# A change to a kernel

A Trainium2 kernel in raw Bass. Each change is traced through the code before it is run; then its result is given, and at the end why.

## The inputs

From the reference program:

~~~python
kernel_name = 'mk_gnn_resnorm_d4_gnn_r16_e42ae9'
~~~

The reference program's inputs, by name, type and shape:

~~~text
x: float32 [6250, 128]
src: int32 [100000]
dst: int32 [100000]
edge_attr_4: float32 [100000, 4]
edge_attr_8: float32 [100000, 8]
node_vec1: float32 [6250, 1]
L0_gnn_w_lin1_s: float32 [32, 32]
L0_gnn_w_lin1_v: float32 [32, 32]
L0_gnn_fc_w1: float32 [8, 64]
L0_gnn_fc_w2: float32 [64, 128]
L0_gnn_w_lin2_s: float32 [64, 32]
L0_gnn_w_lin2_v: float32 [64, 32]
L1_gnn_W0: float32 [128, 256]
L1_gnn_b0: float32 [256]
L1_gnn_W1: float32 [256, 256]
L1_gnn_b1: float32 [256]
L1_gnn_W2: float32 [256, 256]
L1_gnn_b2: float32 [256]
L1_gnn_W3: float32 [256, 128]
L1_gnn_b3: float32 [128]
L1_gnn_a0: float32 [1]
L1_gnn_a1: float32 [1]
L1_gnn_a2: float32 [1]
L1_gnn_g0: float32 [256]
L1_gnn_beta0: float32 [256]
L1_gnn_g1: float32 [256]
L1_gnn_beta1: float32 [256]
L1_gnn_g2: float32 [256]
L1_gnn_beta2: float32 [256]
L2_gnn_W_self: float32 [128, 128]
L2_gnn_b_self: float32 [128]
L2_gnn_W_neigh: float32 [128, 128]
L2_gnn_b_neigh: float32 [128]
L3_gnn_W_src: float32 [128, 128]
L3_gnn_W_dst: float32 [128, 128]
L3_gnn_att_src: float32 [2, 64]
L3_gnn_att_dst: float32 [2, 64]
L3_gnn_bias: float32 [128]
L3_gnn_prelu_w: float32 [128]
~~~

## The kernel

This version passes the check below. Parts that the changes do not touch are left out, as marked.

~~~python
import numpy as np
import concourse.bass as bass
from concourse import mybir
from contextlib import ExitStack
F32 = mybir.dt.float32
I32 = mybir.dt.int32
F16 = mybir.dt.float16
U32 = mybir.dt.uint32
ALU = mybir.AluOpType
ACT = mybir.ActivationFunctionType
AX = mybir.AxisListType
P = 128
N = 6250
E = 100000
D = 128
HID = 256
MUL = 32
NT = -(-N // P)
NB = NT + 1
# ... lines 20 to 23 left out
G8 = 8
NG = 104
RING = 4
NCH = NG * G8
assert NCH >= (TC * P + NB * (P - 1)) // P
SCG = TC // G8
REST = TC - SCG * G8
PW = 136
EV, SRC, LO = 128, 131, 132
# ... lines 33 to 37 left out
NEG = -1.0e38
SEGT = 5
NSEG = NB // SEGT
HEADS, CH = 2, 64
# ... lines 42 to 44 left out
        self.sem, self.n = sem, 0
class Steps:
    def __init__(self, eng, count):
        self.eng, self.c, self.turn, self.per, self.k = eng, count, None, 0, 0
    def loop(self, turn, per):
        self.turn, self.per, self.k = turn, per, 0
# ... lines 51 to 53 left out
        self.turn = None
# ... lines 55 to 63 left out
    def wait(self, but=0):
        self.eng.wait_ge(self.c.sem, self.reached() - but)
class Chip:
    def __init__(self, nc, ctx):
        self.nc, self.ctx = nc, ctx
        sb = self.sb
        self.ps = ctx.enter_context(nc.psum_tensor("ps", [P, 8, 512], F32))
        self.ident = sb("ident", [P, P])
        self.ones = sb("ones", [P, P])
        self.upper = sb("upper", [P, P])
# ... lines 74 to 79 stand in the diff
        self.rstd = sb("rstd", [P, NB])
        self.dinv = sb("dinv", [P, NB])
        self.idx = {k: sb(f"index_{k}", [P, NCH], I32) for k in ("dst", "src")}
        self.lo = {k: sb(f"place_{k}", [P, NCH]) for k in ("dst", "src")}
        self.bin_of = {k: sb(f"bin_of_{k}", [1, NCH], I32) for k in ("dst", "src")}
        self.rows = sb("rows", [P, 2, G8, GW])
# ... lines 86 to 88 left out
        sem = self.sem
        self.ready = sem("constants_ready")
        self.held = sem("held")
        self.dve = sem("dve_step")
# ... lines 93 to 95 left out
        self.store = sem("store_done")
# ... lines 97 to 102 left out
    def sb(self, name, shape, dt=F32):
        return self.ctx.enter_context(self.nc.sbuf_tensor(name, shape, dt))
    def sem(self, name):
        return Count(self.ctx.enter_context(self.nc.semaphore(name)))
# ... lines 107 to 109 left out
def tiles(ap, n, width):
    return ap.rearrange("(n p) f -> p n f", p=P)
def setup(c, A, s):
    nc = c.nc
    with nc.Block() as block:
        @block.gpsimd
        def _(pool):
# ... lines 117 to 121 left out
            pool.affine_select(out=c.ident[:, :], in_=c.ident[:, :], compare_op=ALU.not_equal, fill=1.0,
                               base=0, pattern=[[-1, P]], channel_multiplier=1)
            pool.affine_select(out=c.upper[:, :], in_=c.upper[:, :], compare_op=ALU.is_ge, fill=1.0,
                               base=0, pattern=[[-1, P]], channel_multiplier=1)
            pool.iota(c.iota[:, :], pattern=[[1, P]], base=0, channel_multiplier=0,
                      allow_small_or_imprecise_dtypes=True)
# ... lines 128 to 133 stand in the diff
        def _(dve):
            st = Steps(dve, c.dve)
            st(dve.memset(s.key["dst"][:, :], PADKEY))
# ... lines 137 to 149 left out
        def _(sp):
            sp.wait_ge(c.dve.sem, 2)
            for k in ("dst", "src"):
                sp.dma_start(s.key[k][:, 0:TC - 1], A[k + "_main"]).then_inc(s.keys_loaded.sem, 16)
                sp.dma_start(s.key[k][0:TAIL, TC - 1:TC], A[k + "_tail"]).then_inc(s.keys_loaded.sem, 16)
            sp.wait_ge(s.keys_loaded.sem, 64)
# ... lines 156 to 158 left out
    key, binf, lof, pos, base = s.key[k], s.binf, s.lof[k], s.pos[k], s.base[k]
    masks, runs = (s.mask, s.mask2), (s.run, s.run2)
    st = Steps(dve, c.dve)
# ... lines 162 to 190 left out
    half = NCH // 2
    for i, bank in enumerate((banks[3], banks[0])):
# ... lines 193 to 212 left out
    to, each = (s.pos_i, NCH) if k == "dst" else (pos, 1024)
# ... lines 214 to 221 left out
    half = NCH // 2
    for i, bank in enumerate((banks[3], banks[0])):
        last = pe.matmul(c.ps[0:1, bank, 0:half], c.ones[0:NT, 0:1], s.past[0:NT, i * half:(i + 1) * half],
                         start=True, stop=True)
# ... lines 226 to 230 left out
    st = Steps(dve, c.dve)
# ... lines 232 to 238 left out
        def _(dve):
            sort_dve(c, s, dve, "dst", (4, 5, 6, 7))
            fields(c, s, dve, "src", "dst", s.fld[:, :, 4], s.fld[:, :, 5])
        @block.tensor
        def _(pe):
            sort_pe(c, s, pe, (4, 5, 6, 7))
# ... lines 245 to 253 left out
        def _(act):
            width = 2 * G8 * PW
            view = s.dst_rows.rearrange("(p j) w -> p (j w)", p=P)
            src = c.pay[:, :, :, :].rearrange("p h g w -> p (h g w)")
            with act.Fori(0, NG // 2) as i:
                act.dma_start(view[:, bass.ds(i * width, width)], src).then_inc(s.prefilled.sem, 16)
# ... lines 260 to 263 left out
def groups(eng, total, body, ahead=0, per=2):
# ... lines 265 to 277 left out
def after(i, h, by=1, per=2):
# ... lines 279 to 283 left out
def at(q, per, start, n):
    if isinstance(q, int):
        return slice(q * per + start, q * per + start + n)
    return bass.ds(q * per + start, n)
# ... lines 288 to 335 left out
            st(dve.tensor_copy(s.run[:, :], s.key["dst"][:, :])).wait()
            st(dve.scalar_tensor_tensor(s.run[:, :], s.run[:, :], float(PADKEY), s.run[:, :], ALU.is_lt, ALU.mult)).wait()
            st(dve.scalar_tensor_tensor(s.vsrc, s.run[:, :], 256.0, s.lof["src"], ALU.mult, ALU.add)).wait()
# ... lines 339 to 387 left out
        def _(dve):
            st = Steps(dve, c.dve)
            st(dve.tensor_copy(s.kept_place, s.pos["src"]))
            st(dve.tensor_copy(s.kept_value, s.vsrc))
def split_src(c, s, dve):
    st = Steps(dve, c.dve)
# ... lines 394 to 401 left out
    v, st = c.nc.vector, Steps(dve, c.dve)
# ... lines 403 to 406 left out
    st(v.tensor_scalar(c.lo["src"][:, :], s.sum_i, -1.0, None, ALU.add)).wait()
    st(v.scalar_tensor_tensor(c.idx["src"][:, :], s.sums[:, 0, :], 4.0, s.sums[:, 1, :], ALU.mult, ALU.add))
def load_bins(c, eng, k, q):
    _, vals = c.nc.values_load_multi_w_load_instructions(
        c.bin_of[k][0:1, at(q, G8, 0, G8)], engines=[eng], min_val=0, max_val=NB - 1,
        skip_runtime_bounds_check_because="the sort makes them from 0 to NB - 1")
    return vals
# ... lines 414 to 416 left out
def add_chunk(c, dve, q, j, bin_, width, product):
    dve.wait_ge(c.mm.sem, q * G8 + (c.mm.n + j + 1))
    if not (first(q) and j == 0):
        dve.wait_ge(c.added.sem, q * G8 + (c.added.n + j))
    to = c.acc[:, bass.ds(bin_, 1), 0:width]
    c.nc.vector.tensor_tensor(to, to, product, ALU.add).then_inc(c.added.sem, 1)
# ... lines 423 to 470 left out
        def _(pool):
            def ready(q):
                c.hold(pool, c.idx_ready, c.idx_ready.n + q + 1)
                if q >= RING:
                    c.hold(pool, m.prod, m.prod.n + 2 * (q - RING + 1))
            gather(c, pool, "dst", table, lambda q, j: rows_of(q % RING)[:, j, :], ready)
# ... lines 477 to 552 left out
def gather(c, pool, k, table, to, ready, size=G8, per=RING):
    for q in range(NCH // size):
        ready(q)
        for j in range(size):
            t = q * size + j
            pool.indirect_dma_start(to(q, j), None, table,
# ... lines 559 to 564 stand in the diff
    if r < 2:
        return c.rows[:, r, j, 0:used]
# ... lines 567 to 579 stand in the diff
        def _(act):
            def value(q, r, j):
# ... lines 582 to 585 left out
                for i in range(2):
                    last = nc.scalar.activation(s.row_val[:, z, i, :], s.row_hot[:, z, :], ACT.Copy,
                                                scale=s.columns[:, 2 + i, at(q, per, n0 + j, 1)])
                last.then_inc(m.valued.sem, 1)
# ... lines 590 to 595 stand in the diff
                act.wait_ge(m.placed.sem, m.placed.n + NG * per)
                for i in range(2):
                    for b in range(2):
                        last = nc.scalar.activation(s.sums[:, i, b * half:(b + 1) * half],
                                                    c.ps[:, 4 + 2 * i + b, 0:half], ACT.Copy)
                last.then_inc(m.evicted.sem, 1)
        @block.gpsimd
        def _(pool):
            def ready(q):
                if q >= 2 * RING:
                    c.hold(pool, c.mm, c.mm.n + (q - 2 * RING + 1) * half_group)
            to = lambda q, j: row_of(c, s, q // 2 % RING, (q % 2) * half_group + j, used)[:, 0:width]
            gather(c, pool, k, table, to, ready, half_group, 2 * RING)
        @block.vector
        def _(dve):
            if before:
                before(dve)
            def column(q, r, j):
# ... lines 614 to 618 left out
                nc.vector.tensor_scalar(s.row_hot[:, z, :], s.narrow, s.columns[:, 0, at(q, per, n0 + j, 1)], None,
                                        ALU.is_equal).then_inc(m.column.sem, 1)
            def hot(i, r):
                q = RING * i + r
# ... lines 623 to 637 stand in the diff
        def _(pe):
            def place(t, r, opens=False, ends=False):
                pe.wait_ge(m.valued.sem, t + (m.valued.n + 1))
                for i in range(2):
                    for b in range(2):
# ... lines 643 to 650 stand in the diff
                        landed = c.gathered[2 * r + j // half_group]
                        pe.wait_ge(landed.sem, i * (16 * half_group) + (landed.n + 16 * half_group))
                    if not (first(q) and j < ahead):
                        pe.wait_ge(c.added.sem, q * G8 + (c.added.n + j - ahead + 1))
# ... lines 655 to 659 left out
            written_out(NG, product, RING)
# ... lines 661 to 667 stand in the diff
        m.evicted.n += last_
def node_product(c, s, feed, parts, part_width, products, steps, take):
# ... lines 670 to 737 left out
def one(k):
    return slice(k, k + 1) if isinstance(k, int) else bass.ds(k, 1)
def stats(c, s, st, k, ap):
    c.hold(st.eng, st.c, st.reached())
    return c.nc.vector.bn_stats(s.st6[:, one(k), :].rearrange("p a b -> p (a b)"), ap)
def moments(c, s, dve, width):
    v, st = c.nc.vector, Steps(dve, c.dve)
# ... lines 745 to 759 left out
def root(c, s, to, src, bias, width=None):
# ... lines 761 to 764 left out
        def _(act):
            if width:
                act.wait_ge(m.moments.sem, m.moments.n + 1)
            nc.scalar.activation(to, src, ACT.Sqrt, bias=bias).then_inc(m.rooted.sem, 1)
# ... lines 769 to 778 left out
def normalise(c, s, self_term=False, clear=False, table=None, out=None):
# ... lines 780 to 812 left out
def write_table(c, src, table, width):
    nc = c.nc
    with nc.Block() as block:
        @block.sync
        def _(sp):
            for g in range(NSEG):
                sp.dma_start(tiles(table, NB, width)[:, g * SEGT:(g + 1) * SEGT, :], seg(src, g)).then_inc(c.store.sem, 16)
            sp.wait_ge(c.store.sem, c.store.n + 16 * NSEG)
    c.store.n += 16 * NSEG
# ... lines 822 to 825 left out
        def _(dve):
            Steps(dve, c.dve)(nc.vector.memset(c.acc[:, :, :], value))
CUTS = (0, 8, 16, 24, 32, 40, 45, NT)
NCUT = len(CUTS) - 1
ROOT_GUESS = float(0x5f3759df)
def cut_of(k):
    g = max(i for i in range(NCUT) if CUTS[i] <= k)
    return g, k - CUTS[g]
# ... lines 834 to 838 left out
    n, of = CUTS[g + 1] - CUTS[g] - late, CUTS[g] - CUTS[g - 1]
    return range(CUTS[g - 1] + (i - late) * of // n, CUTS[g - 1] + (i - late + 1) * of // n)
def turn_tiles(c, s, pe, of, parts, weights, width, slots, apart=False):
    m = s.m
    def turn(k):
        if k >= 2:
            pe.wait_ge(m.back.sem, m.back.n + k - 1)
        for a in range(parts):
            last = pe.transpose(c.ps[:, k % 2, a * P:(a + 1) * P], of(k)[:, a * P:(a + 1) * P], c.ident[:, :])
        last.then_inc(m.turned.sem, 1)
# ... lines 849 to 867 left out
def cut_moments(c, s, st, g, width, sign=1.0):
# ... lines 869 to 876 left out
    st.wait(but=1)
# ... lines 878 to 881 left out
    guess = s.guess[:, t]
    st(v.tensor_scalar(guess, var.bitcast(I32), 1, None, ALU.arith_shift_right)).wait()
    v.tensor_scalar(c.rstd[:, t].bitcast(I32), guess, -1.0, ROOT_GUESS, ALU.mult, ALU.add).then_inc(s.m.moments.sem, 1)
def cut_root(c, s, st, g):
    t = slice(CUTS[g], CUTS[g + 1])
    st.eng.wait_ge(s.m.moments.sem, s.m.moments.n + g + 1)
    newton(st, c.rstd[:, t], c.mv[:, t, 1], s.newton[:, t]).then_inc(s.m.rooted.sem, 1)
# ... lines 889 to 894 left out
        last = eng.tensor_tensor(y, y, e, ALU.mult)
# ... lines 896 to 901 left out
    node = lambda k: c.acc[:, k, 0:HID]
# ... lines 903 to 906 left out
        def _(pe):
            turn_tiles(c, s, pe, node, parts, s.w[l], HID, slots)
# ... lines 909 to 957 left out
            def measure(k):
                dve.wait_ge(m.taken.sem, m.taken.n + k + 1)
                st(v.bn_stats(s.st6[:, k, :], node(k)))
# ... lines 961 to 985 left out
        def _(pool):
            st = Steps(pool, c.pool)
            for g in range(NCUT):
                cut_root(c, s, st, g)
        @block.sync
        def _(sp):
            for g in range(NCUT):
                sp.wait_ge(m.part.sem, m.part.n + CUTS[g + 1])
                t = slice(CUTS[g], CUTS[g + 1] if g < NCUT - 1 else NB)
                sp.dma_start(tiles(table, NB, HID)[:, t, :], c.acc[:, t, 0:HID]).then_inc(c.store.sem, 16)
            sp.wait_ge(c.store.sem, c.store.n + 16 * NCUT)
# ... lines 997 to 1004 left out
    node = lambda k: c.x[:, k, :]
    with nc.Block() as block:
        @block.tensor
        def _(pe):
            turn_tiles(c, s, pe, lambda k: c.acc[:, k, 0:HID], 2, s.lin2, 2 * MUL, 2, apart=True)
# ... lines 1010 to 1029 left out
            def measure(k):
                dve.wait_ge(m.taken.sem, m.taken.n + k + 1)
                st(v.bn_stats(s.st6[:, k, :], node(k)))
            def rows(g):
                t = slice(CUTS[g], CUTS[g + 1])
                dve.wait_ge(m.part.sem, m.part.n + CUTS[g + 1])
                v.tensor_tensor(c.acc[:, t, 0:D], c.x[:, t, :], spread(c.dinv[:, t], D),
                                ALU.mult).then_inc(m.joined.sem, 1)
# ... lines 1038 to 1080 left out
        def _(sp):
            for g in range(NCUT):
                t = slice(CUTS[g], CUTS[g + 1] if g < NCUT - 1 else NB)
                sp.wait_ge(m.joined.sem, m.joined.n + g + 1)
                sp.dma_start(tiles(table, NB, D)[:, t, :], c.acc[:, t, 0:D]).then_inc(c.store.sem, 16)
            sp.wait_ge(c.store.sem, c.store.n + 16 * NCUT)
# ... lines 1087 to 1092 left out
def residual_glue(c, s, table):
# ... lines 1094 to 1096 left out
    node = lambda k: c.x[:, k, :]
    with nc.Block() as block:
        @block.tensor
        def _(pe):
            turn_tiles(c, s, pe, lambda k: c.acc[:, k, 0:HID], 2, s.w3, D, slots)
# ... lines 1102 to 1121 left out
            def measure(k):
                dve.wait_ge(m.taken.sem, m.taken.n + k + 1)
                st(v.bn_stats(s.st6[:, k, :], node(k)))
# ... lines 1125 to 1145 left out
        def _(pool):
            st = Steps(pool, c.pool)
            for g in range(NCUT):
# ... lines 1149 to 1151 left out
                pool.wait_ge(m.rooted.sem, m.rooted.n + g + 1)
                t = slice(CUTS[g], CUTS[g + 1])
                pool.tensor_tensor(c.mv[:, t, 0], c.mv[:, t, 0], c.rstd[:, t], ALU.mult).then_inc(m.centred.sem, 1)
        @block.sync
        def _(sp):
            for g in range(NCUT):
                sp.wait_ge(m.part.sem, m.part.n + CUTS[g + 1])
                t = slice(CUTS[g], CUTS[g + 1] if g < NCUT - 1 else NB)
                sp.dma_start(tiles(table, NB, D)[:, t, :], c.x[:, t, :]).then_inc(c.store.sem, 16)
            sp.wait_ge(c.store.sem, c.store.n + 16 * NCUT)
    c.store.n += 16 * NCUT
    for x in (m.turned, m.back, m.multiplied, m.taken, m.part):
# ... lines 1164 to 1169 stand in the diff
        st(c.nc.vector.bn_stats(s.st6[:, one(k), :].rearrange("p a b -> p (a b)"),
                                c.x[:, one(k), :].rearrange("p a b -> p (a b)")))
    st.end(NB)
    st.wait()
def add_gat(c, s):
    nc = c.nc
    with nc.Block() as block:
        @block.vector
        def _(dve):
# ... lines 1179 to 1184 left out
            for g in range(0, NSEG, 2):
# ... lines 1186 to 1204 left out
                for k in range(2):
                    x, a, t = one_of(k)
                    st.wait(but=1)
# ... lines 1208 to 1245 stand in the diff
    with nc.Block() as block:
        @block.scalar
        def _(act):
            def masked(i, r, b):
                q = RING * i + r
                if b == 0:
                    act.wait_ge(c.hot_ready.sem, q + (c.hot_ready.n + 1))
                    nc.scalar.activation(s.mask8[:, :, :], hot_of(r), ACT.Copy, scale=-1.0,
                                         bias=1.0).then_inc(m.masked.sem, 1)
# ... lines 1255 to 1274 left out
            def body(i, r):
# ... lines 1276 to 1280 left out
                nc.scalar.activation(heads(s.wt)[:, :, :, CH], s.z[:, :, :], ACT.Exp).then_inc(m.powered.sem, 1)
                if nxt(i, r):
# ... lines 1283 to 1288 stand in the diff
            factor(0, 0)
            written_out(NG, body, RING)
        @block.gpsimd
        def _(pool):
            def ready(q):
                if q >= RING:
                    c.hold(pool, m.weighted, m.weighted.n + q - RING + 1)
            gather(c, pool, "dst", table, lambda q, j: ring_rows(c, q % RING, width)[:, j, :], ready)
        @block.vector
        def _(dve):
            st = Steps(dve, c.dve)
            def hot(i, r):
# ... lines 1301 to 1303 left out
                nc.vector.tensor_tensor(hot_of(r), c.iota[:, :].unsqueeze(1).broadcast_to([P, G8, P]),
                                        c.lo["dst"][:, at(q, G8, 0, G8)].unsqueeze(2).broadcast_to([P, G8, P]),
                                        ALU.is_equal).then_inc(c.hot_ready.sem, 1)
            def chunk_max(i, r, b):
                q = RING * i + r
                dve.wait_ge(m.flipped.sem, q * 4 + (m.flipped.n + b + 1))
                nc.vector.tensor_reduce(s.mx8[:, 2 * b:2 * b + 2, :].rearrange("p j a -> p (j a)"),
                                        c.ps[:, b % 2, :].rearrange("p (k e) -> p k e", e=P),
# ... lines 1312 to 1320 stand in the diff
                top, ou, ad = s.top[:, r % 2, :, :], s.ou[:, :, :, :], s.nt8[:, :, 0:2]
                pen = s.new_bin[:, at(q, G8, 0, G8)]
# ... lines 1323 to 1369 left out
            def body(i, r):
# ... lines 1371 to 1381 left out
                bins = load_bins(c, mybir.EngineType.DVE, "dst", q)
                for j in range(G8):
                    if nxt(i, r) and j < 5:
# ... lines 1385 to 1390 stand in the diff
            for step in range(5):
# ... lines 1392 to 1397 left out
        def _(pe):
# ... lines 1399 to 1427 left out
            def product(i, r):
# ... lines 1429 to 1432 left out
                for j in range(G8):
                    before = j - 3 if j >= 3 else (-2, -1, -3)[j]
                    if not (first(q) and before < 0):
                        pe.wait_ge(c.added.sem, q * 2 * G8 + (c.added.n + 2 * before + 2))
                    pe.matmul(c.ps[:, 5 + j % 3, 0:width], hot_of(r)[:, j, :], s.wt[:, j, :],
                              start=True, stop=True).then_inc(c.mm.sem, 1)
                    if nxt(i, r, 2):
# ... lines 1440 to 1445 stand in the diff
            look_up(0, 0)
            for j in range(G8):
# ... lines 1448 to 1453 stand in the diff
    for x in (m.scaled, m.flipped, m.reduced):
# ... lines 1455 to 1457 left out
def prepare_weights(c, s):
    nc = c.nc
    v = nc.vector
    with nc.Block() as block:
        @block.sync
        def _(sp):
            sp.wait_ge(c.store.sem, c.store.n)
        @block.scalar
        def _(act):
            act.wait_ge(c.load.sem, c.load.n)
            nc.scalar.activation(s.sig[:, :], s.sig[:, :], ACT.Exp, scale=-1.0).then_inc(s.m.rooted.sem, 1)
        @block.vector
        def _(dve):
# ... lines 1471 to 1474 left out
            st(v.tensor_scalar(s.fc2[:, :], s.fc2[:, :], SILU_NORM * 64 ** -0.5, None, ALU.mult))
# ... lines 1476 to 1485 stand in the diff
            for l in range(3):
# ... lines 1487 to 1492 left out
def gnn(nc, A, out, upto=None):
    with ExitStack() as ctx:
        c = Chip(nc, ctx)
        s = Scratch()
        sb = c.sb
        flat = c.acc[:, :, :].rearrange("p n w -> p (n w)")
        at_ = [0]
        def lay(width, dt=F32):
# ... lines 1501 to 1512 left out
        s.fld = sb("fld", [P, TC, 6])
# ... lines 1514 to 1518 left out
        s.base = {k: sb(f"base_{k}", [P, NB]) for k in ("dst", "src")}
# ... lines 1520 to 1524 left out
        s.ex = s.hot_v[:, :, :, :].rearrange("p j a n -> p (j a n)")[:, 0:2 * SEGT * HID].rearrange(
            "p (g n w) -> p g n w", g=2, n=SEGT)
# ... lines 1527 to 1537 left out
        s.ut = sb("ut", [P, 2, 4 * P])
        s.ut4 = s.ut[:, :, :].rearrange("p a n -> p (a n)").rearrange("p (r n) -> p r n", r=4)
        s.ex2 = (s.hot_v[:, :, :, :].rearrange("p j a n -> p (j a n)"),
# ... lines 1541 to 1547 stand in the diff
        s.sums = fld[:, 0:2 * NCH].rearrange("p (k t) -> p k t", k=2)
        s.sum_i, s.sum_h = (fld[:, i * NCH:(i + 1) * NCH].bitcast(I32) for i in (2, 3))
# ... lines 1550 to 1553 left out
        s.col_hot = free[:, 0:4 * NCH // 2].bitcast(F16).rearrange("p (r t) -> p r t", r=4)
        s.row_hot = s.u[:, :, :].rearrange("p a n -> p (a n)")[:, 0:4 * P // 2].bitcast(F16).rearrange(
# ... lines 1556 to 1561 stand in the diff
        s.drop = sb("drop", [P, G8, HEADS])
        s.factor = sb("factor", [P, 2, G8, HEADS])
        s.nt8 = sb("nt8", [P, G8, 2 * HEADS])
# ... lines 1565 to 1567 left out
        s.nt = sb("nt", [P, NB, HEADS])
        s.rcnt = sb("rcnt", [P, NB])
        s.ndinv = sb("ndinv", [P, NB])
        s.newton = sb("newton", [P, NB])
        s.degree = sb("degree", [P, NB])
        s.guess = s.nt[:, :, :].rearrange("p n h -> p (n h)")[:, 0:NB].bitcast(I32)
        s.has = sb("has", [P, NB])
        s.lin1 = sb("lin1", [P, P])
        s.fc1 = sb("fc1", [8, 64])
        s.fc2 = sb("fc2", [64, P])
        s.lin2 = sb("lin2", [P, 4 * MUL])
# ... lines 1579 to 1585 left out
        s.wself, s.wneigh = sb("wself", [P, D]), sb("wneigh", [P, D])
        s.bself, s.bneigh = sb("bself", [P, D]), sb("bneigh", [P, D])
        s.wg, s.wdst = sb("wg", [P, D + 4]), sb("wdst", [P, D])
        s.att, s.attw = sb("att", [P, 2, D]), sb("attw", [P, 2, D])
        s.bias, s.prelu = sb("bias", [P, D]), sb("prelu", [P, D])
# ... lines 1591 to 1593 left out
        s.weights = [(s.lin1[0:MUL, 0:MUL], A["L0_gnn_w_lin1_s"]),
# ... lines 1595 to 1600 left out
                     (s.w[0][:, :], A["L1_gnn_W0"]), (halves(s.w[1]), two(A["L1_gnn_W1"])),
                     (halves(s.w[2]), two(A["L1_gnn_W2"])), (halves(s.w3), two(A["L1_gnn_W3"])),
# ... lines 1603 to 1609 stand in the diff
        for i in range(3):
            s.weights += [(s.lin1[MUL + i:P:3, MUL * (i + 1):MUL * (i + 2)], A["L0_gnn_w_lin1_v"]),
                          (s.b[i][:, :], each(A[f"L1_gnn_b{i}"])), (s.gain[i][:, :], each(A[f"L1_gnn_g{i}"])),
                          (s.shift[i][:, :], each(A[f"L1_gnn_beta{i}"])), (s.sig[:, i:i + 1], each(A[f"L1_gnn_a{i}"]))]
        dram = lambda name, shape: nc.dram_tensor(name, shape, F32, kind="Internal").ap()
# ... lines 1615 to 1617 left out
        t4, t5 = dram("table_gcn3", (NB * P, HID)), dram("table_mean", (NB * P, D))
        t6 = dram("table_gat", (NB * P, D + HEADS))
# ... lines 1620 to 1623 left out
        s.turned, s.passed, s.binned = c.sem("ends_turned"), c.sem("ends_passed"), c.sem("chunks_binned")
# ... lines 1625 to 1641 left out
        m.fed = c.sem("tile_fed")
        m.turned = c.sem("tile_turned")
        m.back = c.sem("turned_tile_back")
        m.multiplied = c.sem("tile_multiplied")
        m.taken = c.sem("tile_taken")
        m.rooted = c.sem("root_taken")
# ... lines 1648 to 1653 stand in the diff
        m.joined = c.sem("segment_joined")
# ... lines 1655 to 1657 left out
        m.weighted = c.sem("rows_weighted")
# ... lines 1659 to 1664 stand in the diff
    t0, t1, t2, t3, t4, t5, t6 = tables
    ps, acc, x = c.ps, c.acc, c.x
    v = nc.vector
    def flat(ap):
        return ap.rearrange("p a b -> p (a b)")
    def dump():
        with nc.Block() as block:
            @block.sync
            def _(sp):
                sp.dma_start(tiles(out[0:(NT - 1) * P, :], 0, 0), x[:, 0:NT - 1, :]).then_inc(c.store.sem, 16)
                sp.dma_start(out[(NT - 1) * P:N, :], x[0:LASTN, NT - 1, :]).then_inc(c.store.sem, 16)
                sp.wait_ge(c.store.sem, c.store.n + 32)
# ... lines 1677 to 1689 left out
        def _(dve):
            v.memset(acc[:, :, :], 0.0)
            Steps(dve, c.dve)(v.memset(s.prod[:, :, :], 1.0))
# ... lines 1693 to 1706 left out
    with nc.Block() as block:
        @block.vector
        def _(dve):
# ... lines 1710 to 1745 stand in the diff
_PLAIN = ["x", "L0_gnn_w_lin1_s", "L0_gnn_w_lin1_v", "L0_gnn_fc_w1", "L0_gnn_fc_w2", "L0_gnn_w_lin2_s",
# ... lines 1747 to 1773 left out
~~~

## The check

Each version is built for the chip and then run in the instruction-level simulator with its race detector on. The run must end, and the outputs must be finite and agree with the reference within bounds. A version can fail by a data race, a semaphore race, a deadlock, NaN or inf, wrong values, a read of memory that it has not written, or a refusal by the build. The simulator fills memory that was never written with NaN and refuses most reads of bytes that still belong to an earlier tile. The race detector takes semaphore waits and drains, with what follows from them, as order. Queue order serves between TensorE's matmuls and transposes, except in the row-tile case below; on another engine it does not order a compute instruction's write after an earlier compute instruction's read, whatever the distance. It also counts as data races, when nothing orders them, two engines on one PSUM bank and 32-partition quadrant, reads included; two matmuls from different row tiles of one tiling mode into one bank and quadrant; and two Pool instructions in which different Q7 cores both read or both write the same 16 partitions, the cores being counted from each operand's start partition. A wait on an engine's compute instruction covers its earlier compute instructions. Most reads of SBUF or PSUM bytes last written under another tensor's name are refused, padding included.

## Change 1, to the kernel above

~~~diff
--- before.py
+++ after.py
@@ -74,6 +74,7 @@
         self.iota = sb("iota", [P, P])
         self.iota_b = sb("iota_b", [P, NB])
         self.eps = sb("eps", [P, 1])
+        self.own = sb("own", [P, 1])
         self.x = sb("x", [P, NB, D])
         self.acc = sb("acc", [P, NB, AW])
         self.mv = sb("mv", [P, NB, 2])
@@ -128,6 +129,8 @@
             pool.iota(c.iota_b[:, :], pattern=[[1, NB]], base=0, channel_multiplier=0,
                       allow_small_or_imprecise_dtypes=True)
             pool.iota(c.iota_c[:, :], pattern=[[1, NCH]], base=0, channel_multiplier=0,
+                      allow_small_or_imprecise_dtypes=True)
+            pool.iota(c.own[:, :], pattern=[[0, 1]], base=0, channel_multiplier=1,
                       allow_small_or_imprecise_dtypes=True)
             pool.memset(c.eps[:, :], EPS).then_inc(c.ready.sem, 1)
         @block.vector
@@ -559,6 +562,7 @@
                                     bass.IndirectOffsetOnAxis(ap=c.idx[k][:, t:t + 1], axis=0)
                                     ).then_inc(c.gathered[q % per].sem, 16)
 LAG = 2
+OWN = 132
 def row_of(c, s, r, j, used):
     if used <= GW // 2:
         return c.rows[:, r % 2, j, (r // 2) * (GW // 2):(r // 2) * (GW // 2) + used]
@@ -567,13 +571,13 @@
     more = c.pay[:, :, :, :].rearrange("p h j w -> p (h j w)") if r == 2 else \
         s.hot_v[:, :, :, :].rearrange("p j a n -> p (j a n)")
     return more[:, j * HID:j * HID + used]
-def aggregate(c, s, k, table, width, used, columns=(0, 0), before=None):
+def aggregate(c, s, k, table, width, used, columns=(0, 0), before=None, bins=None):
     nc = c.nc
     n0, per = columns
     half, half_group = NCH // 2, G8 // 2
     m = s.m
     step = G8 // per if per else 0
-    ahead = 4 if per else G8
+    ahead = 4 if per or bins is not None else G8
     last_ = n0 + per * NG == NCH
     with nc.Block() as block:
         @block.scalar
@@ -590,6 +594,12 @@
             def body(i, r):
                 for j in range(per):
                     value(RING * i + r, r, j)
+            if bins is not None:
+                for k in range(NT):
+                    act.wait_ge(m.turned.sem, m.turned.n + k + 1)
+                    if k >= 4:
+                        act.wait_ge(m.multiplied.sem, m.multiplied.n + k - 3)
+                    nc.scalar.activation(s.ut4[:, k % 4, 0:P], c.ps[:, 4 + k % 2, 0:P], ACT.Copy).then_inc(m.back.sem, 1)
             if per:
                 written_out(NG, body, RING)
             if per and last_:
@@ -623,15 +633,31 @@
                 if not (first(i) and r < 2):
                     dve.wait_ge(c.mm.sem, q * G8 + (c.mm.n - G8))
                 one_hot(c, r % 2, c.lo[k][:, at(q, G8, 0, G8)].unsqueeze(2))
+            def own(k):
+                dve.wait_ge(m.multiplied.sem, m.multiplied.n + k + 1)
+                nc.vector.tensor_tensor(c.acc[:, k, OWN:OWN + D], c.ps[:, 6 + k % 2, 0:D], s.bself[:, :],
+                                        ALU.add).then_inc(m.taken.sem, 1)
+            def penalties():
+                st = Steps(dve, c.dve)
+                dve.wait_ge(m.sent.sem, m.sent.n + 32)
+                st(nc.vector.tensor_copy(s.bin_all[:, :], s.bin_i[:, :]))
+                st(nc.vector.memset(s.new_bin[:, :], 1.0)).wait()
+                st(nc.vector.tensor_tensor(s.new_bin[:, 1:NCH], s.bin_all[:, 1:NCH], s.bin_all[:, 0:NCH - 1],
+                                           ALU.not_equal)).wait()
+                st(nc.vector.tensor_scalar(s.new_bin[:, :], s.new_bin[:, :], NEG, None, ALU.mult))
             def reduce(i, r):
                 q = RING * i + r
-                bins = load_bins(c, mybir.EngineType.DVE, k, q)
+                numbers = load_bins(c, mybir.EngineType.DVE, k, q)
                 for j in range(G8):
                     if per and j % step == 0:
                         column(q, r, j // step)
-                    add_chunk(c, dve, q, j, bins[j], used, c.ps[:, j % ahead:j % ahead + 1, 0:used])
+                    add_chunk(c, dve, q, j, numbers[j], used, c.ps[:, j % ahead:j % ahead + 1, 0:used])
                     if j == half_group - 1 and after(i, r, 1, RING):
                         hot(*after(i, r, 1, RING))
+                if bins is not None and q % 2 == 0 and 2 <= q < 2 * NT + 2:
+                    own(q // 2 - 1)
+                if bins is not None and q == 9:
+                    penalties()
             hot(0, 0)
             written_out(NG, reduce, RING)
         @block.tensor
@@ -643,8 +669,20 @@
                         last = pe.matmul(c.ps[:, 4 + 2 * i + b, 0:half], s.row_val[:, r, i, :],
                                          s.col_hot[:, r, b * half:(b + 1) * half], start=opens, stop=ends)
                 last.then_inc(m.placed.sem, 1)
+            def turn(k):
+                if k >= 2:
+                    pe.wait_ge(m.back.sem, m.back.n + k - 1)
+                pe.transpose(c.ps[:, 4 + k % 2, 0:P], c.x[:, k, :], c.ident[:, :]).then_inc(m.turned.sem, 1)
+            def multiply(k):
+                pe.wait_ge(m.back.sem, m.back.n + k + 1)
+                if k >= 2:
+                    pe.wait_ge(m.taken.sem, m.taken.n + k - 1)
+                pe.matmul(c.ps[:, 6 + k % 2, 0:D], s.ut4[:, k % 4, 0:P], s.wself[:, :], start=True,
+                          stop=True).then_inc(m.multiplied.sem, 1)
             def product(i, r):
                 q = RING * i + r
+                if bins is not None and q < 2 * NT:
+                    turn(q // 2) if q % 2 == 0 else multiply(q // 2)
                 pe.wait_ge(c.hot_ready.sem, q + (c.hot_ready.n + 1))
                 for j in range(G8):
                     if j % half_group == 0:
@@ -661,7 +699,18 @@
             if per:
                 for z in range(LAG):
                     place(NG * per - LAG + z, (RING * per + z - LAG) % 4, ends=last_ and z == LAG - 1)
+        @block.sync
+        def _(sp):
+            if bins is not None:
+                sp.dma_start(bins, c.bin_of["dst"][:, :]).then_inc(m.sent.sem, 16)
+                sp.wait_ge(m.sent.sem, m.sent.n + 16)
+                sp.dma_start(s.bin_i[:, :], bins[0, :].partition_broadcast(P)).then_inc(m.sent.sem, 16)
+                sp.wait_ge(m.sent.sem, m.sent.n + 32)
     end_pass(c, 2 * RING)
+    if bins is not None:
+        for x in (m.turned, m.back, m.multiplied, m.taken):
+            x.n += NT
+        m.sent.n += 32
     if per:
         for x in (m.column, m.valued, m.placed):
             x.n += NG * per
@@ -1164,6 +1213,150 @@
         x.n += NT
     for x in (m.centred, m.moments, m.rooted):
         x.n += NCUT
+NORMAL, TURN, MULTIPLY, ROWS = 14, 16, 17, 18
+def mean_glue(c, s, table):
+    nc = c.nc
+    v, m = nc.vector, s.m
+    node = lambda k: c.x[:, k, :]
+    part = lambda k: s.ut4[:, k % 4, P:2 * P]
+    width = D + HEADS
+    shelf = lambda g: s.ex2[g % 2][:, 0:(CUTS[g + 1] - CUTS[g]) * width].rearrange("p (n w) -> p n w", w=width)
+    with nc.Block() as block:
+        @block.tensor
+        def _(pe):
+            def turn(k):
+                if k >= 2:
+                    pe.wait_ge(m.back.sem, m.back.n + k - 1)
+                pe.transpose(c.ps[:, k % 2, 0:P], c.acc[:, k, 0:P], c.ident[:, :]).then_inc(m.turned.sem, 1)
+            def multiply(k):
+                pe.wait_ge(m.back.sem, m.back.n + k + 1)
+                if k >= 2:
+                    pe.wait_ge(m.taken.sem, m.taken.n + k - 1)
+                pe.matmul(c.ps[:, 2 + k % 2, 0:D], s.ut4[:, k % 4, 0:P], s.wneigh[:, :], start=True,
+                          stop=True).then_inc(m.multiplied.sem, 1)
+            def turn_node(k):
+                pe.wait_ge(m.part.sem, m.part.n + k + 1)
+                if k >= 2:
+                    pe.wait_ge(m.node_back.sem, m.node_back.n + k - 1)
+                pe.transpose(c.ps[:, 4 + k % 2, 0:P], node(k), c.ident[:, :]).then_inc(m.node_turned.sem, 1)
+            def multiply_node(k):
+                pe.wait_ge(m.node_back.sem, m.node_back.n + k + 1)
+                if k >= 2:
+                    pe.wait_ge(m.node_taken.sem, m.node_taken.n + k - 1)
+                pe.matmul(c.ps[:, 6 + k % 2, 0:D + 4], s.u4[:, k % 4, :], s.wg[:, :], start=True,
+                          stop=True).then_inc(m.node_multiplied.sem, 1)
+            turn(0)
+            turn(1)
+            for k in range(NT + ROWS):
+                if k < NT:
+                    multiply(k)
+                if k + 2 < NT:
+                    turn(k + 2)
+                if 0 <= k - TURN < NT:
+                    turn_node(k - TURN)
+                if 0 <= k - MULTIPLY < NT:
+                    multiply_node(k - MULTIPLY)
+        @block.scalar
+        def _(act):
+            def back(k):
+                act.wait_ge(m.turned.sem, m.turned.n + k + 1)
+                if k >= 4:
+                    act.wait_ge(m.multiplied.sem, m.multiplied.n + k - 3)
+                nc.scalar.activation(s.ut4[:, k % 4, 0:P], c.ps[:, k % 2, 0:P], ACT.Copy).then_inc(m.back.sem, 1)
+            def normal(k):
+                g, i = cut_of(k)
+                if i == 0:
+                    act.wait_ge(m.centred.sem, m.centred.n + g + 1)
+                nc.scalar.activation(node(k), node(k), ACT.Identity, scale=c.rstd[:, k:k + 1],
+                                     bias=c.mv[:, k, 0:1]).then_inc(m.part.sem, 1)
+            def node_back(k):
+                act.wait_ge(m.node_turned.sem, m.node_turned.n + k + 1)
+                if k >= 4:
+                    act.wait_ge(m.node_multiplied.sem, m.node_multiplied.n + k - 3)
+                nc.scalar.activation(s.u4[:, k % 4, :], c.ps[:, 4 + k % 2, 0:P], ACT.Copy).then_inc(m.node_back.sem, 1)
+            def rows(k):
+                g, i = cut_of(k)
+                act.wait_ge(m.node_multiplied.sem, m.node_multiplied.n + k + 1)
+                if i == 0 and g >= 2:
+                    act.wait_ge(m.shelf[g % 2].sem, m.shelf[g % 2].n + 16 * (g // 2))
+                nc.scalar.activation(shelf(g)[:, i, :], c.ps[:, 6 + k % 2, 0:width], ACT.Copy)
+                nc.scalar.activation(s.nt[:, k, :], c.ps[:, 6 + k % 2, width:width + HEADS],
+                                     ACT.Copy).then_inc(m.node_taken.sem, 1)
+            for k in range(NT + ROWS):
+                if k < NT:
+                    back(k)
+                if 0 <= k - NORMAL < NT:
+                    normal(k - NORMAL)
+                if 0 <= k - ROWS < NT:
+                    rows(k - ROWS)
+                if 0 <= k - TURN < NT:
+                    node_back(k - TURN)
+        @block.vector
+        def _(dve):
+            st = Steps(dve, c.dve)
+            def take(k):
+                dve.wait_ge(m.multiplied.sem, m.multiplied.n + k + 1)
+                v.scalar_tensor_tensor(part(k), c.ps[:, 2 + k % 2, 0:D], s.rcnt[:, k:k + 1], c.acc[:, k, OWN:OWN + D],
+                                       ALU.mult, ALU.add).then_inc(m.taken.sem, 1)
+            def bias(k):
+                dve.wait_ge(m.taken.sem, m.taken.n + k + 1)
+                v.scalar_tensor_tensor(part(k), s.bneigh[:, :], s.has[:, k:k + 1], part(k), ALU.mult,
+                                       ALU.add).then_inc(m.shifted.sem, 1)
+            def residual(k):
+                dve.wait_ge(m.shifted.sem, m.shifted.n + k + 1)
+                v.scalar_tensor_tensor(node(k), part(k), 0.0, node(k), ALU.max, ALU.add).then_inc(m.cut.sem, 1)
+            def measure(k):
+                dve.wait_ge(m.cut.sem, m.cut.n + k + 1)
+                st(v.bn_stats(s.st6[:, k, :], node(k)))
+                g = cut_of(k)[0]
+                if k == CUTS[g + 1] - 1:
+                    cut_moments(c, s, st, g, D, -1.0)
+            st(v.tensor_scalar(s.has[:, :], c.acc[:, :, D], 0.0, None, ALU.is_gt))
+            st(v.tensor_scalar(s.rcnt[:, :], c.acc[:, :, D], 1.0, None, ALU.max)).wait()
+            st(v.reciprocal(s.rcnt[:, :], s.rcnt[:, :])).wait()
+            for k in range(NT + 3):
+                if k < NT:
+                    take(k)
+                if 0 <= k - 1 < NT:
+                    bias(k - 1)
+                if 0 <= k - 2 < NT:
+                    residual(k - 2)
+                if 0 <= k - 3 < NT:
+                    measure(k - 3)
+                if k == 4:
+                    v.memset(s.nt[:, NT:NB, :], 0.0)
+                    v.memset(s.top[:, :, :, :], NEG)
+                    v.tensor_scalar(s.bin_hot, s.bin_all[0:NB, :], c.own[0:NB, :], None, ALU.is_equal)
+        @block.gpsimd
+        def _(pool):
+            st = Steps(pool, c.pool)
+            for g in range(NCUT):
+                t = slice(CUTS[g], CUTS[g + 1])
+                cut_root(c, s, st, g)
+                pool.wait_ge(m.rooted.sem, m.rooted.n + g + 1)
+                pool.tensor_tensor(c.mv[:, t, 0], c.mv[:, t, 0], c.rstd[:, t], ALU.mult).then_inc(m.centred.sem, 1)
+                pool.wait_ge(m.taken.sem, m.taken.n + CUTS[g + 1])
+                pool.memset(c.acc[:, t, :], 0.0)
+            pool.memset(c.acc[:, NT:NB, :], 0.0)
+        @block.sync
+        def _(sp):
+            for g in range(NCUT):
+                sp.wait_ge(m.node_taken.sem, m.node_taken.n + CUTS[g + 1])
+                sp.dma_start(tiles(table, NB, width)[:, CUTS[g]:CUTS[g + 1], :], shelf(g)
+                             ).then_inc(m.shelf[g % 2].sem, 16)
+            sp.dma_start(tiles(table, NB, width)[:, NT:NB, 0:D], c.x[:, NT:NB, :]).then_inc(c.store.sem, 16)
+            sp.dma_start(tiles(table, NB, width)[:, NT:NB, D:width], c.x[:, NT:NB, 0:HEADS]).then_inc(c.store.sem, 16)
+            sp.wait_ge(c.store.sem, c.store.n + 32)
+            for h in range(2):
+                sp.wait_ge(m.shelf[h].sem, m.shelf[h].n + 16 * ((NCUT + 1 - h) // 2))
+    c.store.n += 32
+    for h in range(2):
+        m.shelf[h].n += 16 * ((NCUT + 1 - h) // 2)
+    for x in (m.turned, m.back, m.multiplied, m.taken, m.part, m.shifted, m.cut, m.node_turned, m.node_back,
+              m.node_multiplied, m.node_taken):
+        x.n += NT
+    for x in (m.centred, m.moments, m.rooted):
+        x.n += NCUT
 def tile_stats(c, s, dve, st):
     with dve.Fori(0, NB) as k:
         st.loop(k, 1)
@@ -1208,38 +1401,12 @@
                     st(nc.vector.tensor_tensor(x, x, a, ALU.add))
             st.wait()
             tile_stats(c, s, dve, st)
-def bin_starts(c, s):
-    nc = c.nc
-    half = NCH // 2
-    with nc.Block() as block:
-        @block.vector
-        def _(dve):
-            st = Steps(dve, c.dve)
-            st(nc.vector.tensor_copy(s.bin_row[0:1, :], c.bin_of["dst"][:, :])).wait()
-            dve.sem_inc(s.m.fed.sem, 1)
-            dve.wait_ge(s.m.turned.sem, s.m.turned.n + 1)
-            for i in range(2):
-                st(nc.vector.tensor_copy(s.bin_all[:, i * half:(i + 1) * half], c.ps[:, i, 0:half]))
-            st(nc.vector.memset(s.new_bin[:, :], 1.0)).wait()
-            st(nc.vector.tensor_tensor(s.new_bin[:, 1:NCH], s.bin_all[:, 1:NCH], s.bin_all[:, 0:NCH - 1],
-                                       ALU.not_equal)).wait()
-            st(nc.vector.tensor_scalar(s.new_bin[:, :], s.new_bin[:, :], NEG, None, ALU.mult))
-            nc.vector.memset(s.top[:, :, :, :], NEG)
-            nc.vector.memset(c.acc[:, :, :], 0.0)
-        @block.tensor
-        def _(pe):
-            pe.wait_ge(s.m.fed.sem, s.m.fed.n + 1)
-            for i in range(2):
-                last = pe.matmul(c.ps[:, i, 0:half], c.ones[0:1, :], s.bin_row[0:1, i * half:(i + 1) * half],
-                                 start=True, stop=True)
-            last.then_inc(s.m.turned.sem, 1)
-    s.m.fed.n += 1
-    s.m.turned.n += 1
 def attend(c, s, table):
     nc = c.nc
     m = s.m
     HW = CH + 1
     width = HEADS * HW
+    half = NCH // 2
     nxt = lambda i, r, by=1: after(i, r, by, RING)
     hot_of = lambda r: c.hot[:, r, :, :] if r < 2 else s.hot_more[:, r - 2, :, :]
     heads = lambda ap: ap.rearrange("p j (h u) -> p j h u", h=HEADS)
@@ -1283,6 +1450,12 @@
                     masked(*nxt(i, r), 3)
                     turned(*nxt(i, r))
                     factor(*nxt(i, r))
+            for a in range(HEADS):
+                for b in range(2):
+                    act.wait_ge(m.listed.sem, m.listed.n + 2)
+                    last = nc.scalar.activation(s.nt_of[:, b * half:(b + 1) * half, a], c.ps[:, (6, 7, 0, 1)[2 * a + b], 0:half],
+                                                ACT.Copy)
+            last.then_inc(m.listed.sem, 1)
             for b in range(4):
                 masked(0, 0, b)
             turned(0, 0)
@@ -1312,9 +1485,7 @@
                                         AX.X, ALU.max).then_inc(m.reduced.sem, 1)
             def node_scores(i, r):
                 q = RING * i + r
-                bins = load_bins(c, mybir.EngineType.DVE, "dst", q)
-                for j in range(G8):
-                    nc.vector.tensor_copy(s.nt8[:, j:j + 1, 0:2], s.nt[:, bass.ds(bins[j], 1), :])
+                nc.vector.tensor_copy(s.nt8[:, :, 0:2], s.nt_of[:, at(q, G8, 0, G8), :])
                 st(nc.vector.tensor_copy(s.top[:, r % 2, 0, :], s.top[:, 1 - r % 2, G8, :]))
             def running_max(i, r, step):
                 q = RING * i + r
@@ -1385,6 +1556,9 @@
                         running_max(*nxt(i, r), j)
                     add(q, r, j, bins[j])
             hot(0, 0)
+            dve.wait_ge(m.node_turned.sem, m.node_turned.n + 1)
+            nc.vector.tensor_copy(s.scores_t[:, :], c.ps[0:NB, 5, 0:HEADS * P]).then_inc(m.listed.sem, 1)
+            dve.wait_ge(m.listed.sem, m.listed.n + 3)
             node_scores(0, 0)
             for b in range(4):
                 chunk_max(0, 0, b)
@@ -1440,6 +1614,15 @@
                         turn(*nxt(i, r, 2), j)
                 if nxt(i, r):
                     look_up(*nxt(i, r))
+            for a in range(HEADS):
+                last = pe.transpose(c.ps[0:NB, 5, a * P:(a + 1) * P], s.nt[:, :, a], c.ident[:, :])
+            last.then_inc(m.node_turned.sem, 1)
+            pe.wait_ge(m.listed.sem, m.listed.n + 1)
+            for a in range(HEADS):
+                for b in range(2):
+                    last = pe.matmul(c.ps[:, (6, 7, 0, 1)[2 * a + b], 0:half], s.scores_t[:, a * P:(a + 1) * P],
+                                     s.bin_hot[:, b * half:(b + 1) * half], start=True, stop=True)
+            last.then_inc(m.listed.sem, 1)
             for j in range(G8):
                 turn(0, 0, j)
             flip(0, 0)
@@ -1448,6 +1631,8 @@
                 turn(0, 1, j)
             written_out(NG, product, RING)
     end_pass(c, RING)
+    m.node_turned.n += 1
+    m.listed.n += 3
     c.added.n += NCH
     for x in (m.turned, m.back):
         x.n += 2 * NG
@@ -1476,10 +1661,12 @@
             scale = 0.25 * (2 * MUL) ** -0.5
             st(v.tensor_scalar(s.lin2[:, :], s.lin2[:, :], scale, None, ALU.mult)).wait()
             st(v.tensor_scalar(s.lin2[0:MUL, 0:MUL], s.lin2[0:MUL, 0:MUL], 3 ** -0.5, None, ALU.mult))
-            st(v.tensor_tensor(s.attw[:, 0, :], s.wg[:, 0:D], s.att[:, 0, :], ALU.mult))
+            heads = lambda ap: ap.rearrange("p (h u) -> p h u", h=HEADS)
+            of = heads(s.wg[:, 0:D + HEADS])
+            st(v.tensor_tensor(heads(s.attw[:, 0, :]), of[:, :, 0:CH], heads(s.att[:, 0, :]), ALU.mult))
             st(v.tensor_tensor(s.attw[:, 1, :], s.wdst[:, :], s.att[:, 1, :], ALU.mult)).wait()
-            st(v.tensor_reduce(s.wg[:, D:D + 4], s.attw[:, :, :].rearrange("p a (h u) -> p (a h) u", h=HEADS),
-                               AX.X, ALU.add))
+            st(v.tensor_reduce(of[:, :, CH], heads(s.attw[:, 0, :]), AX.X, ALU.add))
+            st(v.tensor_reduce(s.wg[:, D + HEADS:D + 2 * HEADS], heads(s.attw[:, 1, :]), AX.X, ALU.add))
             dve.wait_ge(s.m.rooted.sem, s.m.rooted.n + 1)
             st(v.tensor_scalar(s.sig[:, :], s.sig[:, :], 1.0, None, ALU.add)).wait()
             st(v.reciprocal(s.sig[:, :], s.sig[:, :])).wait()
@@ -1541,7 +1728,9 @@
                  c.pay[:, :, :, :].rearrange("p h j w -> p (h j w)"))
         s.st6 = sb("st6", [P, NB, 6])
         fld = s.fld[:, :, :].rearrange("p t w -> p (t w)")
-        s.new_bin, s.bin_all, s.bin_row = (fld[:, i * NCH:(i + 1) * NCH] for i in range(3))
+        s.new_bin, s.bin_all = fld[:, 0:NCH], fld[:, 2 * NCH:3 * NCH]
+        s.bin_i = fld[:, NCH:2 * NCH].bitcast(I32)
+        s.u4 = s.u[:, :, :].rearrange("p a n -> p (a n)").rearrange("p (r n) -> p r n", r=4)
         kept = c.pay[:, :, :, :].rearrange("p h j w -> p (h j w)")
         s.kept_place, s.kept_value = (kept[:, i * TC:(i + 1) * TC] for i in range(2))
         s.columns = fld[:, 0:4 * NCH].rearrange("p (k t) -> p k t", k=4)
@@ -1556,6 +1745,9 @@
             "p (r n) -> p r n", r=4)
         s.row_val = s.ut[:, :, :].rearrange("p a n -> p (a n)")[:, 0:4 * P].bitcast(F16).rearrange(
             "p (r k n) -> p r k n", r=4, k=2)
+        s.nt_of = fld[:, NCH + 2 * G8 * P:3 * NCH + 2 * G8 * P].rearrange("p (t a) -> p t a", a=HEADS)
+        s.scores_t = s.ut[0:NB, :, :].rearrange("p a n -> p (a n)")[:, 0:HEADS * P]
+        s.bin_hot = s.ex2[0][0:NB, 2 * G8 * P:2 * G8 * P + NCH]
         s.hot_more = fld[:, NCH:NCH + 2 * G8 * P].rearrange("p (h j n) -> p h j n", h=2, j=G8)
         s.top = sb("top", [P, 2, G8 + 1, HEADS])
         s.ou = sb("ou", [P, 2, G8, HEADS])
@@ -1603,7 +1795,8 @@
                      (s.b3[:, :], each(A["L1_gnn_b3"])),
                      (s.wself[:, :], A["WsT"]), (s.wneigh[:, :], A["WnT"]),
                      (s.bself[:, :], each(A["L2_gnn_b_self"])), (s.bneigh[:, :], each(A["L2_gnn_b_neigh"])),
-                     (s.wg[:, 0:D], A["L3_gnn_W_src"]), (s.wdst[:, :], A["L3_gnn_W_dst"]),
+                     (s.wg[:, 0:D + HEADS].rearrange("p (h u) -> p h u", h=HEADS)[:, :, 0:CH],
+                      A["L3_gnn_W_src"].rearrange("k (h u) -> k h u", h=HEADS)), (s.wdst[:, :], A["L3_gnn_W_dst"]),
                      (s.att[:, 0, :], each(A["L3_gnn_att_src"].rearrange("h u -> (h u)"))),
                      (s.att[:, 1, :], each(A["L3_gnn_att_dst"].rearrange("h u -> (h u)"))),
                      (s.bias[:, :], each(A["L3_gnn_bias"])), (s.prelu[:, :], each(A["L3_gnn_prelu_w"]))]
@@ -1648,6 +1841,13 @@
         m.moments = c.sem("moments_ready")
         m.part = c.sem("segment_ready")
         m.centred = c.sem("segment_centred")
+        m.node_turned = c.sem("node_turned")
+        m.node_back = c.sem("turned_node_back")
+        m.node_multiplied = c.sem("node_multiplied")
+        m.node_taken = c.sem("node_rows_taken")
+        m.sent = c.sem("bins_sent")
+        m.listed = c.sem("scores_listed")
+        m.shelf = [c.sem(f"shelf_stored_{h}") for h in range(2)]
         m.shifted = c.sem("segment_shifted")
         m.cut = c.sem("segment_cut")
         m.powered = c.sem("exponential_taken")
@@ -1659,6 +1859,7 @@
         m.ea = [c.sem(f"edge_scalars_loaded_{h}") for h in range(2)]
         m.sc = [c.sem(f"rows_scattered_{h}") for h in range(2)]
         m.pay = [c.sem(f"payload_loaded_{r}") for r in range(4)]
+        s.bins = nc.dram_tensor("bins_of_chunks", (1, NCH), I32, kind="Internal").ap()
         run(c, A, s, out, (t0, t1, t2, t3, t4, t5, t6), upto)
 def run(c, A, s, out, tables, upto):
     nc = c.nc
@@ -1710,36 +1911,10 @@
             st = Steps(dve, c.dve)
             for r in range(2):
                 st(v.memset(c.rows[:, :, :, r * (GW // 2) + D:r * (GW // 2) + D + 1], 1.0))
-    aggregate(c, s, "src", t5, D, D + 1)
-    with nc.Block() as block:
-        @block.vector
-        def _(dve):
-            st = Steps(dve, c.dve)
-            st(v.tensor_scalar(s.has[:, :], acc[:, :, D], 0.0, None, ALU.is_gt))
-            st(v.tensor_scalar(s.rcnt[:, :], acc[:, :, D], 1.0, None, ALU.max)).wait()
-            st(v.reciprocal(s.rcnt[:, :], s.rcnt[:, :]))
-    def feed_mean(k, slot):
-        nc.scalar.activation(s.u[:, slot, 0:D], flat(acc[:, one(k), 0:D]), ACT.Copy, scale=s.rcnt[:, one(k)])
-        return nc.scalar.activation(s.u[:, slot, D:2 * D], flat(x[:, one(k), :]), ACT.Copy)
-    def take_mean(st, k, bank):
-        t, y = s.ex[:, 0, 0, 0:D], flat(x[:, one(k), :])
-        st(v.scalar_tensor_tensor(t, s.bneigh[:, :], s.has[:, one(k)], ps[:, bank, 0:D], ALU.mult, ALU.add)).wait()
-        st(v.tensor_tensor(t, t, s.bself[:, :], ALU.add)).wait()
-        st(v.scalar_tensor_tensor(y, t, 0.0, y, ALU.max, ALU.add))
-        return stats(c, s, st, k, y)
-    node_product(c, s, feed_mean, 2, P, [(0, s.wneigh[:, :], 0, D, True, False), (1, s.wself[:, :], 0, D, False, True)],
-                 3, take_mean)
-    normalise(c, s, table=t5)
+    aggregate(c, s, "src", t5, D, D + 1, bins=s.bins)
+    mean_glue(c, s, t6)
     if upto == 2:
         return dump()
-    def take_gat(st, k, bank):
-        to = flat(acc[:, one(k), 0:D + HEADS]).rearrange("p (h u) -> p h u", h=HEADS)
-        st(v.tensor_copy(to[:, :, 0:CH], ps[:, bank, 0:D].rearrange("p (h u) -> p h u", h=HEADS)))
-        st(v.tensor_copy(to[:, :, CH], ps[:, bank, D:D + HEADS]))
-        return v.tensor_copy(flat(s.nt[:, one(k), :]), ps[:, bank, D + HEADS:D + 2 * HEADS])
-    node_product(c, s, feed_x, 1, P, [(0, s.wg[:, :], 0, D + 4, True, True)], 2, take_gat)
-    write_table(c, acc[:, :, 0:D + HEADS], t6, D + HEADS)
-    bin_starts(c, s)
     attend(c, s, t6)
     add_gat(c, s)
     normalise(c, s, out=out)
~~~

### Trace

1. Hunks in order.
   - `c.own` [P,1]: a new SBUF tensor and its iota.
   - `aggregate` gains `bins`: `ahead` becomes 4, so products use banks 0 to 3. Transposes use banks 4/5 and products 6/7, through `ut4`, with `turned/back/multiplied/taken`. `penalties` and two sync DMAs use `m.sent`.
   - `mean_glue` is new: all eight banks, `ut4`, `u4`, `s.nt`, `rcnt`, `has`, `bin_hot`, shelves, and a clear of `acc`.
   - `bin_starts` is removed.
   - `attend`: `nt_of` is made by transposes and matmuls, with `m.listed`.
   - Weights: `wg` columns are interleaved per head.
   - Views: `new_bin`, `bin_all`, `bin_i`, `u4`, `nt_of`, `scores_t`, `bin_hot`.
   - Semaphores and the DRAM tensor `bins_of_chunks` are added, and `run` now calls `mean_glue`.

2. `c.own`: `iota(c.own...)` runs on Pool in `setup`'s Block, and its only reader is in `mean_glue`'s, a later Block. The tensor itself is 4 bytes per partition. Closed.

3. Aggregate pipeline. PE runs `turn(0)` at q=0 and `multiply(0)` at q=1; DVE runs `own(0)` at q=2. In the middle, `turn(20)` at q=40 waits `back` 19, so bank 4 was read by copy 18. `multiply(20)` waits `taken` 19, so `own(18)` has read bank 6. ACT copy 20 waits `multiplied` 17, freeing `ut4[:,0]`. Last: `own(48)` at q=98, inside 104. Can PE and DVE wait in a ring? `multiply(k)` at q=2k+1 needs `own(k-2)` at reduce q=2k-2, which needs only earlier products. No cycle. The four product banks are guarded by `j - ahead + 1` with ahead 4.

4. `own` writes `acc` columns 132 to 259 and the chunk adds write 0 to 128, so they are disjoint. AW's value is left out. The shape of `s.u` is also left out, so `u4`'s row width cannot be computed here.

5. `penalties`: SP waits 16 between its two DMAs and DVE waits 32, the full count that the Trainium skill's DMA page asks for. `bin_i` is fld[832:1664], `new_bin` 0:832, `bin_all` 1664:2496: disjoint. The memset is waited on before the compare writes `new_bin`.

6. `mean_glue`, DVE chain. Step k runs `take(k)`, `bias(k-1)`, `residual(k-2)`, `measure(k-3)`, each waiting on its predecessor's semaphore. `take(k)` reuses `part` slot k%4; `measure(k-4)` in step k-1 has waited for `residual(k-4)`. Closed. The Pool clear of `acc` waits `taken` to the cut's end, which implies the transposes and the reads of column D. Closed.

7. PSUM in `mean_glue`: `turn(k+2)` waits `back` k+1; `multiply(k)` waits `taken` k-1; `turn_node(k)` waits `node_back` k-1; `multiply_node(k)` waits `node_taken` k-1. Each of the four pairs alternates behind its reader. Closed.

8. New writer of `s.nt`: ACT `rows(k)` does `activation(s.nt[:, k, :], ...)`, flat columns 2k and 2k+1. Does anything else own those bytes during this block? The view lines say yes: `s.guess = s.nt[:, :, :].rearrange("p n h -> p (n h)")[:, 0:NB].bitcast(I32)`. The root guess uses `guess = s.guess[:, t]`, then `st(v.tensor_scalar(guess, var.bitcast(I32), 1, None, ALU.arith_shift_right)).wait()`, ending in an increment of `m.moments`. That is the DVE moment code, which `measure` calls at each cut's end. Cut g therefore writes and reads flat columns CUTS[g] to CUTS[g+1]-1.

9. Is the delay in `rows` enough?
   - Cuts 0 and 1: `rows(0)` is at ACT step 18, after `normal(4)`, which needs cut 0's `centred`. `rows(4)` writes columns 8 and 9 at step 22, after `normal(8)`, which waits cut 1. Both are ordered after the guess.
   - Cut 2: columns 16 to 23 are nodes 8 to 11. `rows(8)` is at ACT step 26, where `normal` has reached only node 12, in cut 1. The guess of cut 2 is made by `measure(23)` in DVE step 26.

10. Other order for `rows(8)` after that guess: it waits `node_multiplied` 9. `multiply_node(8)` is in PE step 25, after `multiply(25)`, which waits `taken` 24, thus `take(23)` in DVE step 23. That precedes `measure(23)`. `back(26)` needs `turn(26)` in PE step 24, earlier still. The shelf wait belongs to `i == 0`; for node 8 g is 1, so it does not apply. Nothing places the guess before `rows(8)`.

11. Order the other way: `measure(23)` follows `take(26)`, which waits `multiplied` 27, thus `multiply(26)` and `back(26)`. `back(26)` is issued before `rows(8)` in ACT step 26, so its increment does not cover `rows(8)`. Nodes 9 to 11 come later still. ACT's score write and DVE's guess write and read of columns 16 to 23 are unordered both ways.

12. Later cuts: cut 3 has columns 24 to 31, nodes 12 to 15, ACT steps 30 to 33. `measure(31)` is in DVE step 34, after `take(34)`, which needs `back(34)`, after those rows. There the order exists and is wrong: the guess overwrites finished scores with shifted integer bits. Cuts 4 to 6 do likewise for nodes 16 to 24. So the values are also damaged, later than the race.

13. Remaining places. `scores_t`, `bin_hot` and `nt_of` (fld[2880:4544] of at least 4692) are written before their reads: `listed` goes 1, 2, 3 through DVE, PE, ACT, each waiting on the previous. `bin_hot` reads `bin_all` in `mean_glue`, before `hot_more` covers it in `attend`. The `wg` layout [64, score, 64, score, 2 scores] matches the interleaved `rows` copy.

14. Forecast: the alias of `s.guess` on `s.nt` is met in the third cut of `mean_glue`, as unordered accesses by ScalarE and VectorE to the same SBUF columns. That follows from the waits on every schedule. The wrong scores of cuts 3 to 6 would only show in the final comparison, so a data race should be reported first.

Verdict before the run: it fails with a data race (chance of passing: 4 in 100).

### Result

The version failed with a data race.

~~~text
RaceCondition: Single-core race (core 0)
WRITE(nt) without proper synchronization with prior op WRITE(nt) which is Activation instruction #6446, but this WRITE is only synchronized with Activation instructions through #6443.
Prior Instruction I-112574 : ACT Activation out=[dt.float32@nt_set+16:[[100, 128], [1, 2]]] in=[dt.float32@ps_set+3202:[[4096, 128], [1, 2]], 0, 1, 0] func=ActivationFunctionType.Copy  update:S[node_rows_taken]++1
Current Instruction I-113180 : DVE TensorScalarPtr wait:S[dve_step]>=1189 out=[dt.int32@nt_set+16:[[100, 128], [1, 8]]] in=[dt.int32@mv_set+33:[[100, 128], [2, 8]], 1] op0=AluOpType.arith_shift_right reverse0=False op1=AluOpType.bypass reverse1=False apply_transpose=False is_tensor_scalar_addr=False is_scalar_tensor_tensor=False is_tensor_tensor_scan=False negate_second_output=False  update:S[dve_step]++1
~~~

## Trying a fix

Steps 8 to 11 found this. The prior op is the score copy of `rows(8)` at `nt_set+16`; the current DVE op is cut 2's shift into `s.guess`, columns 16 to 23, ordered only through Activation #6443, not #6446. The guess needs bytes outside `s.nt`, for step 12's later cuts too.

~~~diff
--- before.py
+++ after.py
@@ -1763,5 +1763,5 @@
         s.newton = sb("newton", [P, NB])
         s.degree = sb("degree", [P, NB])
-        s.guess = s.nt[:, :, :].rearrange("p n h -> p (n h)")[:, 0:NB].bitcast(I32)
+        s.guess = s.newton[:, :].bitcast(I32)
         s.has = sb("has", [P, NB])
         s.lin1 = sb("lin1", [P, P])
~~~

The guess moves to `s.newton`, at no cost in space. `cut_moments` reads it before the last instruction's increment of `m.moments`, and `cut_root` waits for that count before `newton` uses the same cut's columns, so its scratch writes come after. Other cuts use other columns. The risk is a left-out use of `s.newton` or `s.guess` outside this order, or a second fault in the still unrun end of `mean_glue` or in `attend`. Chance of passing: 84 in 100.

The patched version failed with a data race.

~~~text
RaceCondition: Single-core race (core 0)
WRITE(newton) without proper synchronization with prior op READ(newton) which is Pool instruction #1643, but this WRITE is only synchronized with Pool instructions through #1629.
Prior Instruction I-24642 :  PL TensorTensor wait:S[pool_step]>=14 out=[dt.float32@dinv_set:[[50, 128], [1, 50]]] in=[dt.float32@dinv_set:[[50, 128], [1, 50]], dt.float32@newton_set:[[50, 128], [1, 50]]] op=AluOpType.mult  update:S[tile_fed]++1
Current Instruction I-24300 : DVE TensorScalarPtr wait:S[dve_step]>=598 out=[dt.int32@newton_set:[[50, 128], [1, 8]]] in=[dt.int32@mv_set+1:[[100, 128], [2, 8]], 1] op0=AluOpType.arith_shift_right reverse0=False op1=AluOpType.bypass reverse1=False apply_transpose=False is_tensor_scalar_addr=False is_scalar_tensor_tensor=False is_tensor_tensor_scan=False negate_second_output=False  update:S[dve_step]++1
~~~

### A second try, on top of the first

The cause held, but the first patch fell short: it moved the guess onto bytes with a concurrent user. The prior op is Pool #1643, which multiplies `dinv` by all 50 columns of `newton`; the current op is the DVE shift for cut 0 into `newton` columns 0 to 7, ordered with Pool only through #1629. So a left-out use of `s.newton` for `dinv` overlaps the first cuts of an earlier block, before `mean_glue`. A repair can use bytes that the cut's own moment code already owns. `c.rstd[:, t]` is that place: the instruction that reads the guess writes exactly these words, after the shift has been waited for. It can read them in place. Restoring the `s.guess` view leaves any left-out earlier use as it was, and takes no space.

~~~diff
--- before.py
+++ after.py
@@ -929,5 +929,5 @@
     st(v.scalar_tensor_tensor(var, mo, 0.25 * width, var, ALU.mult, ALU.add)).wait()
     st(v.tensor_scalar(var, var, 1.0 / width, EPS, ALU.mult, ALU.add)).wait()
-    guess = s.guess[:, t]
+    guess = c.rstd[:, t].bitcast(I32)
     st(v.tensor_scalar(guess, var.bitcast(I32), 1, None, ALU.arith_shift_right)).wait()
     v.tensor_scalar(c.rstd[:, t].bitcast(I32), guess, -1.0, ROOT_GUESS, ALU.mult, ALU.add).then_inc(s.m.moments.sem, 1)
@@ -1763,5 +1763,5 @@
         s.newton = sb("newton", [P, NB])
         s.degree = sb("degree", [P, NB])
-        s.guess = s.newton[:, :].bitcast(I32)
+        s.guess = s.nt[:, :, :].rearrange("p n h -> p (n h)")[:, 0:NB].bitcast(I32)
         s.has = sb("has", [P, NB])
         s.lin1 = sb("lin1", [P, P])
~~~

The shift and the subtraction now share the words of `c.rstd[:, t]`, with the same `.wait()` between them, and `cut_root` still waits for `m.moments`. In `mean_glue` no printed line then writes `s.nt` except the scores and the pad memset. The new risk is a left-out read of `c.rstd` ordered only before the second instruction, which is unlikely. The larger risk is a second fault in the end of `mean_glue` or in `attend`, which has not run yet. Chance of passing: 85 in 100.

The patched version passed the check.

The run confirms that the guess in `c.rstd[:, t]` passes the check; the patched version was not run on a chip. The patch cures the fault: the two uses no longer share bytes, no wait is added, and nothing of the change or of its overlap is given up. The first try's "Other cuts use other columns" was no protection, since Pool read all 50 columns of `newton`. Both tries relied on left-out uses.

## Why change 1 failed

The deciding rule, from the check and the messages, is that two engines' accesses to one SBUF range need a wait when either writes. It covers the scores against the guess, and also the Pool read of `newton` that the first patch collided with. The Trainium skill's architecture page calls unsynced access to the same memory a real hazard.

In the passing kernel the alias was safe: the scores were written by `take_gat` in a `node_product` call made after `normalise`. The change merges the phases.

A chip would be harmed: a guess landing second replaces scores, and from cut 3 on the waits force that order (not run).

The trace in hindsight. The forecast was right, and the deciding steps 8 to 11 hold. Step 8's column range for the guess rested on the slice `t` in `cut_moments`, whose definition is left out; the message settles it for cut 2. Step 13's "at least 4692" rests on the left-out value of TC. Step 12's second effect, ordered overwriting of scores in cuts 3 to 6, was not run; the patched version lacks it, since the guess no longer shares bytes with `s.nt`.

To carry over. When a change merges phases that used to run one after another, list the scratch views laid over a tensor the merged phase now writes, and check that the waits, directly or through other engines, order each view's use and that write.
